# A change to a kernel

A Trainium2 kernel in raw Bass. Each change is traced through the code before it is run; then its result is given, and at the end why.

## The inputs

From the reference program:

~~~python
kernel_name = 'mk_lm_tower_d1_tok_ids512_r4_b3e938'
~~~

The reference program's inputs, by name, type and shape:

~~~text
x: int32 [32, 96]
L0_tok_emb: float32 [8000, 128]
L0_tok_Wq: float32 [128, 128]
L0_tok_bq: float32 [128]
L0_tok_Wk: float32 [128, 128]
L0_tok_bk: float32 [128]
L0_tok_Wv: float32 [128, 128]
L0_tok_bv: float32 [128]
L0_tok_attn_scale: float32 [128]
L0_tok_Wo: float32 [128, 128]
L0_tok_bo: float32 [128]
L0_tok_g1: float32 [128]
L0_tok_beta1: float32 [128]
L0_tok_W1: float32 [128, 512]
L0_tok_bf1: float32 [512]
L0_tok_W2: float32 [512, 128]
L0_tok_bf2: float32 [128]
L0_tok_g2: float32 [128]
L0_tok_beta2: float32 [128]
L0_attn_Wq: float32 [1024, 128]
L0_attn_Wk: float32 [1024, 128]
L0_attn_Wv: float32 [1024, 128]
L0_attn_Wo: float32 [128, 1024]
L0_ffn_ln1_g: float32 [128]
L0_ffn_ln1_b: float32 [128]
L0_ffn_Wr: float32 [128, 64]
L0_ffn_codebook: float32 [64, 64]
L0_ffn_W1: float32 [64, 128, 512]
L0_ffn_b1: float32 [64, 512]
L0_ffn_W2: float32 [64, 512, 128]
L0_ffn_b2: float32 [64, 128]
L0_ffn_Ws1: float32 [128, 256]
L0_ffn_bs1: float32 [256]
L0_ffn_Ws2: float32 [256, 128]
L0_ffn_bs2: float32 [128]
L0_ffn_ffln_g: float32 [128]
L0_ffn_ffln_b: float32 [128]
L0_ffn_Wf1: float32 [128, 512]
L0_ffn_bf1: float32 [512]
L0_ffn_Wf2: float32 [512, 128]
L0_ffn_bf2: float32 [128]
~~~

## The kernel

This version passes the check below. Parts that the changes do not touch are left out, as marked.

~~~python
from contextlib import ExitStack
import concourse.bass as bass
import numpy as np
from concourse import mybir
F32 = mybir.dt.float32
I32 = mybir.dt.int32
U32 = mybir.dt.uint32
ACT = mybir.ActivationFunctionType
ALU = mybir.AluOpType
AX = mybir.AxisListType
B, N, D = 32, 96, 128
G = 2
PAIRS = B // G
TN = G * N
T = B * N
VOCAB, DFF, H = 8000, 512, 8
FC = DFF // D
E, DR, TOPK, DSH = 64, 64, 2, 256
SC2 = DSH // D
TILE = 128
SLOTS = 16
ROWS_AHEAD = 8
BLOCK = 8
FIXED = 52
LEAST = 3
MOST = -(-((T * TOPK - E) // TILE + E - FIXED) // BLOCK)
MAXT = FIXED + MOST * BLOCK
RESULT_SEMS = 8
SINGLE = 4
ROWS4, TILES3 = 4, 3
NT = T // TILE
NB = NT // G
NBT = G * TILE
RELAY = BLOCK + 1
PAGES = E * T // TILE
FILLS = PAIRS
FILLS_AHEAD = 4
HALF = T // FILLS // 2
DC = D + 1
NO_ID = 8192
ROWS_FIRST = 3
QG = 4
SPLIT = 2
QM = N // (QG * SPLIT)
CQ = 3
CPB = QM // CQ
CH = G * CPB
CW = SPLIT * QG * CQ * N
TRING = 4
DEPTH = 5
VC = D + 2
EPS_TOK, EPS = 1e-6, 1e-5
SCALE = 1.0 / float(D) ** 0.5
TEMP = 0.7
SHARED = 0.25
MASKED = 1.0e30
DVE_LINKS = 14
WCOLS = 2 * DFF + FC + D
ROWS = ["bo", "g2", "beta2", "bs2", "fbf2"]
def known(value):
    return isinstance(value, int)
def wait(eng, sem, value, most=None):
    if known(value):
        if most is not None:
            value = min(value, most)
        if value <= 0:
            return
    eng.wait_ge(sem, value)
def in_turns(eng, body, loop=None):
    first, past = DEPTH, PAIRS - 1
    for n in range(-1, first):
        body(n)
    if loop is not None:
        loop.enter(first)
    with eng.Fori(first, past) as n:
        if loop is not None:
            loop.at(n)
        body(n)
    if loop is not None:
        loop.leave(past)
    for n in range(past, PAIRS + DEPTH):
        body(n)
def at(n, k, stage, *which):
    p = n - k
    if not known(p) or 0 <= p < PAIRS:
        stage(p, *which)
def program(nc, io, out):
    with ExitStack() as ctx:
        def sb(name, shape, dt=F32):
            return ctx.enter_context(nc.sbuf_tensor(name, shape, dt))
        def ps(name):
            return ctx.enter_context(nc.psum_tensor(name, [128, 512], F32))
        rows_dram = nc.dram_tensor("rows_dram", ((PAGES + 1) * TILE, DC), F32).ap()
        x_dram = nc.dram_tensor("x_dram", (T, D), F32).ap()
        eo_dram = nc.dram_tensor("eo_dram", (TOPK * T, D), F32).ap()
# ... lines 96 to 175 left out
        ysh = kept[:, 0:NT * D].rearrange("p (j n) -> p j n", j=NB)
# ... lines 177 to 179 left out
        hrow = [prT_all[:, r * DC:(r + 1) * DC] for r in range(ROWS_AHEAD)]
# ... lines 181 to 211 left out
        ttab = sb("ttab", [1, 2 * MAXT + 2], I32)
        toff = sb("toff", [TILE, ROWS_AHEAD], I32)
# ... lines 214 to 218 left out
        sh = act_h[:, :, :].rearrange("p i (c n) -> p i c n", c=SC2)
# ... lines 220 to 241 left out
        s = {n: ctx.enter_context(nc.semaphore("s_" + n)) for n in [
# ... lines 243 to 255 left out
        s_h, s_st = ([s[f"{n}{r}"] for r in range(ROWS_AHEAD)] for n in ("h", "st"))
        BANK_S = [big[1], big[0], big[2], big[0]]
        BANK_T = [big[1], big[2], big[0], big[2]]
        BANK_G = [big[0], big[1], big[2], big[0]]
        BANK_V = [big[1], big[2], big[0], big[1]]
        block = ctx.enter_context(nc.Block())
        def gate(eng, sem, value):
            eng.wait_ge(sem, value)
            eng.sem_inc(s["gate"], 1)
        def blocks_less(eng, n):
            at = MAXT + n
            return eng.value_load(ttab[0:1, at:at + 1], min_val=LEAST - n, max_val=MOST - n)
        def number(t):
            return t if known(t) else t[0] * BLOCK + (FIXED + t[1])
        def of_ring(t, size):
            return (t if known(t) else FIXED + t[1]) % size
        def uses(t, size):
            if known(t):
                return t // size + 1
            r = FIXED + t[1]
            return t[0] + len(range(r % size, FIXED, size)) + 1
        def later(t, n):
            return t + n if t + n < FIXED else (0, t + n - FIXED)
        def result_sem(j):
            return j if j < SINGLE else SINGLE + (j - SINGLE) // 2
        def next_tile(t):
            if known(t):
                return t + 1 if t + 1 < FIXED else (0, 0)
            return (t[0], t[1] + 1) if t[1] + 1 < BLOCK else (t[0] + 1, 0)
        def tile_less(t, n):
            if known(t):
                return t - n
            if t[1] >= n:
                return (t[0], t[1] - n)
            return (t[0] - 1, t[1] - n + BLOCK) if not known(t[0]) or t[0] > 0 else FIXED + t[1] - n
        def of_pair(t, p):
            return t[:, bass.ds(p * G * TOPK, G * TOPK)]
        def pair_of(t, p):
            return t[0:N, bass.ds(p, 1), :, :].rearrange("p a g d -> p (a g) d")
        @block.sync
        def _(sp):
            def load(dst, src, sem):
                sp.dma_start(dst, src).then_inc(sem, 16)
            load(tok_i[:, :], io["x"], s["ids"])
            load(ident[:, :], io["ident"], s["ld_a"])
# ... lines 301 to 321 left out
            load(wf2[:, :, :], io["L0_ffn_Wf2"].rearrange("(c p) n -> p c n", p=D), s["late"])
            sp.wait_ge(s["zeros"], 1)
            def fill(f, before=None):
                if before is not None:
                    gate(sp, s["filled"], before)
                parts = rows_dram[0:PAGES * TILE, :].rearrange("(e q r) c -> q e (r c)", e=E, r=HALF)
                for h in range(2):
                    sp.dma_start(
                        parts[bass.ds(f * 2 + h, 1), :, :].rearrange("q e (a n) -> (q e) a n", a=FILLS),
                        zeros[h * E:(h + 1) * E, 0:HALF * DC // FILLS].unsqueeze(1)
                        .to_broadcast([E, FILLS, HALF * DC // FILLS])).then_inc(s["filled"], 16)
            def store_x(p):
                gate(sp, s["res"], p + 1)
                sp.dma_start(x_dram[bass.ds(p * TN, TN), :].rearrange("(g n) d -> n g d", g=G),
                             pair_of(res, p)).then_inc(s["x_st"], 16)
            sp.wait_ge(s["x1"], 1)
            sp.dma_start(rows_dram[PAGES * TILE:, :], zeros[:, 0:DC]).then_inc(s["filled"], 16)
            for f in range(FILLS_AHEAD):
                fill(f, 32 * f + 16)
            store_x(0)
            with sp.Fori(1, FILLS - FILLS_AHEAD + 1) as p:
                store_x(p)
                fill(p + (FILLS_AHEAD - 1), 32 * (p + (FILLS_AHEAD - 1)) + 16)
            with sp.Fori(FILLS - FILLS_AHEAD + 1, PAIRS) as p:
                store_x(p)
            sp.wait_ge(s["ttab"], 1)
            def load_expert(t):
                slot = of_ring(t, SLOTS)
                e = sp.value_load(ttab[0:1, bass.ds(number(t), 1)], min_val=0, max_val=E - 1)
                sp.dma_start(wslot[:, slot, :], io["wpack"][bass.ds(e, 1), :, :]).then_inc(s_w[slot], 16)
            def next_expert(t):
                if known(t):
                    sp.wait_ge(s["eo"], t + 1)
                else:
                    gate(sp, s["eo"], number(t) + 1)
                load_expert(later(t, SLOTS) if known(t) else (t[0] + 1, t[1]))
            def load_rows(t):
                r = of_ring(t, ROWS_AHEAD)
                page = sp.value_load(ttab[0:1, bass.ds(number(t) + (MAXT + 2), 1)], min_val=0, max_val=PAGES)
                sp.dma_start(hrow[r], rows_dram.rearrange("(t p) c -> t p c", p=TILE)[bass.ds(page, 1), :, :]
                             .rearrange("a p c -> (a p) c")).then_inc(s_h[r], 16)
            def next_rows(t):
                if known(t):
                    sp.wait_ge(s["toff"], t + 1)
                else:
                    gate(sp, s["toff"], number(t) + 1)
                load_rows(later(t, ROWS_AHEAD) if known(t) else (t[0] + 1, t[1]))
            for t in range(ROWS_FIRST):
                load_expert(t)
            sp.wait_ge(s["scat"], 16 * TOPK * B)
            for t in range(ROWS_AHEAD):
                load_rows(t)
            for t in range(ROWS_FIRST, SLOTS):
                load_expert(t)
            for t in range(FIXED):
                if t == BLOCK:
                    sp.wait_ge(s["x_st"], 16 * PAIRS)
                    load(xr.rearrange("p j (g d) -> p (j g) d", g=G), x_dram.rearrange("(q r) d -> r q d", r=TILE),
                         s["x_back"])
                next_rows(t)
                if t and t - 1 + SLOTS < FIXED + BLOCK:
                    next_expert(t - 1)
            blocks = blocks_less(sp, 0)
            with sp.Fori(0, blocks - 1) as v:
                for r in range(BLOCK):
                    next_rows((v, r))
                    if r:
                        next_expert((v, r - 1))
                next_expert((v, BLOCK - 1))
            for r in range(ROWS_AHEAD):
                gate(sp, s_st[of_ring((0, r), ROWS_AHEAD)], (blocks + (uses((0, r), ROWS_AHEAD) - 1)) * 16)
            def load_results(first, past):
                load(er[:, first:past, :, :].rearrange("p a (g k) d -> p (a g) (k d)", k=TOPK),
                     eo_dram.rearrange("(q r k) d -> r q (k d)", r=TILE, k=TOPK)[:, first * G:past * G, :],
                     s[f"er{result_sem(first)}"])
            for j in range(SINGLE):
                load_results(j, j + 1)
            for j in range(SINGLE, NB, 2):
                load_results(j, j + 2)
            def store_out(p):
                gate(sp, s["of"], p + 1)
                sp.dma_start(out.rearrange("b n d -> (b n) d")[bass.ds(p * NBT, NBT), :]
                             .rearrange("(g r) d -> r g d", g=G), of[:, :, :]).then_inc(s["out"], 16)
            store_out(0)
            with sp.Fori(1, NB) as p:
                store_out(p)
            sp.wait_ge(s["out"], 16 * NB)
        @block.gpsimd
        def _(pool):
# ... lines 411 to 414 left out
            def gather_emb(pairs, sem):
                for p in pairs:
                    for g in range(G):
                        b = p * G + g
                        pool.indirect_dma_start(
                            res[0:N, p, g, :], None, io["L0_tok_emb"],
                            bass.IndirectOffsetOnAxis(ap=eidx[:, b:b + 1].bitcast(U32), axis=0),
                            bounds_check=VOCAB - 1, oob_is_err=False).then_inc(sem, 16)
            pool.wait_ge(s["ids"], 17)
# ... lines 424 to 435 left out
            def keep_x(p):
                pool.wait_ge(s["xs"], p + 1)
                pool.tensor_copy(pair_of(res, p), xs[:, :, :]).then_inc(s["kept"], 1)
            def root(p, n):
                pool.wait_ge(s["var_" + n], p + 1)
                pool.tensor_tensor(rstd[n][:, :], ve[n][:, :], neghalf[:, 0:G], ALU.pow)\
                    .then_inc(s["rstd_" + n], 1)
            def roots_h1(p):
                pool.wait_ge(s["var_h1"], p + 1)
                pool.tensor_tensor(rstd_h[:, :], ve_h[:, :], neghalf[:, :], ALU.pow).then_inc(s["rstd_h1"], 1)
            def normalise(p, k):
                pool.wait_ge(s["rs2"], 4 * p + k + 1)
                v = pr[:, 4 * k:4 * k + 4, :]
                pool.tensor_tensor(v, v, rs2[:, 4 * k:4 * k + 4].unsqueeze(2).to_broadcast([N, 4, N]),
                                   ALU.mult).then_inc(s["pn"], 1)
            def keep_rows(p):
                if not (known(p) and p == 0):
                    gate(pool, s["scat"], p * 16 * G * TOPK)
                gate(pool, s["tn"], p + 1)
                pool.tensor_copy(rows_now[:, :, 0:D].rearrange("p (g k) d -> p g k d", g=G),
                                 tn[:, :, :].unsqueeze(2).to_broadcast([N, G, TOPK, D]))
                pool.tensor_copy(rows_now[:, :, D], choice[:, bass.ds(p * G * TOPK, G * TOPK)]).then_inc(s["tid"], 1)
            def scatter_rows(p, g):
                if g == 0:
# ... lines 460 to 462 left out
                for k in range(TOPK):
                    j = g * TOPK + k
                    pool.indirect_dma_start(
                        rows_dram, bass.IndirectOffsetOnAxis(ap=slot_now[:, j:j + 1].bitcast(U32), axis=0),
                        rows_now[:, j, :], None, bounds_check=E * T - 1,
                        oob_is_err=False).then_inc(s["scat"], 16)
            def body(n):
                at(n, 2, root, "x2")
# ... lines 471 to 482 left out
            def store_rows(t):
                if known(t):
                    pool.wait_ge(s["eo"], t + 1)
                else:
                    gate(pool, s["eo"], number(t) + 1)
                r = of_ring(t, ROWS_AHEAD)
                pool.indirect_dma_start(
                    eo_dram, bass.IndirectOffsetOnAxis(ap=toff[:, r:r + 1].bitcast(U32), axis=0),
                    eo[r], None, bounds_check=TOPK * T - 1, oob_is_err=False).then_inc(s_st[r], 16)
# ... lines 492 to 497 left out
            def rstd_last(j):
                pool.wait_ge(s["fve"], j + 1)
                pool.tensor_tensor(frstd[:, :], fve[:, :], fhalf[:, :], ALU.pow).then_inc(s["frstd"], 1)
# ... lines 501 to 503 left out
        def _(act):
            act.preload_act_table(ACT.Exp)
            def tanh(p, c):
                act.wait_ge(s["add"], p * CH + c + 1)
                v = ring[c % TRING]
                act.activation(v, v, ACT.Tanh).then_inc(s["tanh"], 1)
            def xT_copy(p):
                act.wait_ge(s["xs_t"], p + 1)
                act.activation(xT[:, :], b_t[:, 0:TN], ACT.Identity).then_inc(s["xT"], 1)
            def exp1(p):
                act.wait_ge(s["nmax"], p + 1)
                for x in range(SPLIT):
                    last = act.activation(p1[:, x, :], p_score[:, x, :], ACT.Exp, bias=nmax[:, x:x + 1])
                last.then_inc(s["exp1"], 1)
            def x1T_affine(p):
                act.wait_ge(s["x1_t"], p + 1)
                act.activation(x1T[:, :], b_t[:, 0:TN], ACT.Identity, bias=beta1, scale=g1).then_inc(s["x1T"], 1)
                act.activation(x1bT[:, :], b_t[:, 0:TN], ACT.Identity, bias=b1f2[:, :], scale=g1)\
                    .then_inc(s["x1bT"], 1)
            def relu(p, k):
                act.wait_ge(s["f"], 2 * p + k + 1)
                for j in range(2):
                    c = 2 * k + j
                    last = act.activation(hid[:, c, :], [big[2], big[1]][k][:, j * TN:(j + 1) * TN], ACT.Relu,
                                          bias=bf1[:, c:c + 1])
                last.then_inc(s["f_ev"], 1)
            def xaT_copy(p):
                act.wait_ge(s["xa_t"], p + 1)
                act.activation(xaT[:, :], b_t[:, 0:TN], ACT.Identity).then_inc(s["xaT"], 1)
            def g_copy(p, k):
                act.wait_ge(s["hg"], 4 * p + k + 1)
                act.activation(gT[:, 2 * k:2 * k + 2, :].rearrange("p a n -> p (a n)"),
                               BANK_G[k][:, 0:2 * TN], ACT.Identity).then_inc(s["hg_ev"], 1)
            def vv_copy(p, k):
                act.wait_ge(s["hv"], 4 * p + k + 1)
                act.activation(vv[:, k // 2, (k % 2) * 512:(k % 2 + 1) * 512],
                               BANK_V[k][0:N, :], ACT.Identity).then_inc(s["hv_ev"], 1)
            def exp2(p, k):
                act.wait_ge(s["s2_ev"], 4 * p + k + 1)
                for j in range(4 * k, 4 * k + 4):
                    last = act.activation(pr[:, j, :], pr[:, j, :], ACT.Exp, bias=mx2[:, j:j + 1],
                                          scale=-1.0, accum_out=es2[:, j:j + 1])
                last.then_inc(s["exp2"], 1)
            def prT_copy(p, k):
                act.wait_ge(s["t2"], 4 * p + k + 1)
                act.activation(prT[:, 4 * k:4 * k + 4, :].rearrange("p a n -> p (a n)"),
                               BANK_T[k][0:N, 0:4 * N], ACT.Identity).then_inc(s["t2_ev"], 1)
            def hT_affine(p):
                act.wait_ge(s["tn_t"], p + 1)
                act.activation(hall[:, bass.ds(p, 1), :].rearrange("p a n -> p (a n)"), b_t[:, 0:TN],
                               ACT.Identity, bias=ln1_b, scale=ln1_g).then_inc(s["hT"], 1)
            def rT_copy(p):
                act.wait_ge(s["r"], p + 1)
                act.activation(rT[:, :], p_rT, ACT.Identity).then_inc(s["rT"], 1)
            def silu_shared(j):
                if j == 0:
                    act.wait_ge(s["filled"], 16 + 32 * FILLS)
                    act.preload_act_table(ACT.Silu)
                act.wait_ge(s["sh_ps"], j + 1)
                if j >= 2:
                    act.wait_ge(s["ys"], j - 1)
                for c in range(SC2):
                    last = act.activation(sh[:, j % 2, c, :], big[j % 2][:, c * NBT:(c + 1) * NBT], ACT.Silu,
                                          bias=bs1[:, c:c + 1])
                last.then_inc(s["sh"], 1)
            def silu_some(p, first, past):
                if known(p) and p == PAIRS - 1:
                    for j in range(first, past):
                        silu_shared(j)
            def body(n):
                at(n, 0, tanh, 1)
# ... lines 575 to 593 left out
                at(n, 2, g_copy, 3)
                at(n, -1, xT_copy)
                at(n, 2, vv_copy, 0)
                at(n, 0, tanh, 6)
                at(n, 2, vv_copy, 1)
                at(n, 1, x1T_affine)
                at(n, 2, vv_copy, 2)
                at(n, 2, exp2, 0)
                at(n, 0, tanh, 7)
                at(n, 1, relu, 0)
                at(n, 1, relu, 1)
                at(n, -1, tanh, 0)
                at(n, 2, exp2, 1)
            act.wait_ge(s["ld_a"], 16 * 5)
            in_turns(act, body)
            for j in range(2, NB):
                silu_shared(j)
            def silu(t):
                act.wait_ge(s["g1"], number(t) + 1)
                i, slot = of_ring(t, 2), of_ring(t, SLOTS)
                for c in range(FC):
                    last = act.activation(act_h[:, i, c * TILE:(c + 1) * TILE],
                                          big[i][:, c * TILE:(c + 1) * TILE], ACT.Silu,
                                          bias=wslot[:, slot, 2 * DFF + c:2 * DFF + c + 1])
                last.then_inc(s["silu"], 1)
            for t in range(FIXED):
                silu(t)
            blocks = blocks_less(act, 0)
            with act.Fori(0, blocks) as v:
                for r in range(BLOCK):
                    silu((v, r))
            act.wait_ge(s["gaps_t"], 1)
            act.preload_act_table(ACT.Exp)
            act.activation(gap_e[:, :], gaps_t[:, :], ACT.Exp, scale=1.0 / TEMP).then_inc(s["gap_e"], 1)
            act.preload_act_table(ACT.Silu)
            def silu_last(j):
                for c in range(FC):
                    if c % 2 == 0:
                        act.wait_ge(s["f1"], 2 * j + c // 2 + 1)
                    act.activation(fh[:, c, :], big[c // 2][:, (c % 2) * NBT:(c % 2 + 1) * NBT],
                                   ACT.Silu, bias=fbf1[:, c:c + 1]).then_inc(s["fa"], 1)
            def f_affine(j):
                act.wait_ge(s["fT_ps"], j + 1)
                act.activation(fT[:, :], b_o[:, 0:NBT], ACT.Identity, bias=ffln_b, scale=ffln_g)\
                    .then_inc(s["fT"], 1)
            def step(j):
                silu_last(j - 1)
                f_affine(j)
            f_affine(0)
            step(1)
            with act.Fori(2, NB) as j:
                step(j)
            silu_last(NB - 1)
        @block.vector
        def _(dve):
            class Chain:
                count, base, first = 0, None, 0
                def __init__(self, links):
                    self.links, self.marks = links, {}
                def link(self, ins):
                    self.count += 1
                    ins.then_inc(s["chain"], 1)
                def now(self):
                    return self.count if self.base is None else self.base + self.count
                def wait(self):
                    dve.wait_ge(s["chain"], self.now())
                def gate(self):
                    gate(dve, s["chain"], self.now())
                def mark(self, name):
                    self.marks[name] = self.now()
                def wait_for(self, name):
                    dve.wait_ge(s["chain"], self.marks[name])
                def gate_for(self, name):
                    gate(dve, s["chain"], self.marks[name])
                def enter(self, n):
                    self.start, self.first = self.count, n
                def at(self, n):
                    self.base = n * self.links + (self.start - self.first * self.links)
                    self.count = 0
                def leave(self, n):
                    assert self.count == self.links, self.count
                    self.base, self.count = None, self.start + (n - self.first) * self.links
# ... lines 676 to 690 left out
            def qk_evac(p):
                dve.wait_ge(s["qk"], p + 1)
                wait(dve, s["add"], p * CH)
                dve.tensor_scalar(qT[:, :], b_qk[:, 0:TN], bqk[:, :], None, ALU.add).then_inc(s["qk_ev"], 1)
                dve.wait_ge(s["qk_ev"], p + 1)
# ... lines 696 to 738 left out
            def v_rows(p):
                dve.wait_ge(s["vp"], p + 1)
                wait(dve, s["att"], p)
                dve.tensor_tensor(vrow[:, :, 0:D], p_vp, v_bias[:, :].unsqueeze(1).to_broadcast([N, G, D]),
                                  ALU.add).then_inc(s["vp_ev"], 1)
            def softmax1_max(p):
                dve.wait_ge(s["score"], CH * (p + 1))
                dve.tensor_reduce(nmax[:, :], p_score, AX.X, ALU.max, negate=True).then_inc(s["nmax"], 1)
            def p1T_copy(p):
                dve.wait_ge(s["p1t"], p + 1)
                dve.tensor_copy(p1T[:, :, :].rearrange("p g (x m) -> p x g m", m=QM),
                                b_t[0:N, 0:SPLIT * 128].rearrange("p (x r) -> p x r", r=32)[:, :, 0:G * QM]
                                .rearrange("p x (g m) -> p x g m", g=G)).then_inc(s["p1T"], 1)
            def stats(n, x):
                for g in range(G):
                    last = dve.bn_stats(stat[n][:, g, :], x[:, g, :])
                ch.link(last)
                ch.mark("stat_" + n)
            def means(p, n):
                ch.gate_for("stat_" + n)
                for g in range(G):
                    last = dve.bn_aggr(mv[n][:, g, :], stat[n][:, g, :])
                ch.link(last)
                ch.mark("mv_" + n)
# ... lines 763 to 771 left out
            def x1_sums(p):
                dve.wait_ge(s["att"], p + 1)
                ch.link(dve.reciprocal(rsum[:, :], p_att[:, :, D]))
                ch.mark("rsum")
            def x1_rows(p):
                dve.wait_ge(s["kept"], p + 1)
                ch.wait_for("rsum")
                for g in range(G):
                    last = dve.scalar_tensor_tensor(x1[:, g, :], p_att[:, g, 0:D], rsum[:, g:g + 1],
                                                    pair_of(res, p)[:, g, :], ALU.mult, ALU.add)
                last.then_inc(s["x1"], 1)
            def x1_stats(p):
                dve.wait_ge(s["x1"], p + 1)
                stats("x1", x1)
            def x1_norm(p):
                dve.wait_ge(s["rstd_x1"], p + 1)
                for g in range(G):
                    last = dve.tensor_scalar(x1h[:, g, :], x1[:, g, :], mv["x1"][:, g, 0:1], rstd["x1"][:, g:g + 1],
                                             ALU.subtract, ALU.mult)
                last.then_inc(s["x1h"], 1)
            def x2_stats(p):
                dve.wait_ge(s["y2"], p + 1)
                stats("x2", p_y)
            def x2_rows(p):
                ch.wait_for("mv_x2")
                for g in range(G):
                    last = dve.scalar_tensor_tensor(xg[:, g, :], p_y[:, g, :], mv["x2"][:, g, 0:1],
                                                    row["g2"][:, :], ALU.subtract, ALU.mult)
                last.then_inc(s["x2"], 1)
            def x2_norm(p):
                dve.wait_ge(s["rstd_x2"], p + 1)
                dve.wait_ge(s["x2"], p + 1)
                wait(dve, s["o_init"], p)
                for g in range(G):
                    last = dve.scalar_tensor_tensor(h0[:, g, :], xg[:, g, :], rstd["x2"][:, g:g + 1],
                                                    row["beta2"][:, :], ALU.mult, ALU.add)
                last.then_inc(s["h0_rows"], 1)
            def h0_stats(p):
                dve.wait_ge(s["h0_rows"], p + 1)
                stats("h0", h0)
            def xa_norm(p):
                dve.wait_ge(s["rstd_h0"], p + 1)
                for g in range(G):
                    last = dve.tensor_scalar(xa[:, g, :], h0[:, g, :], mv["h0"][:, g, 0:1], rstd["h0"][:, g:g + 1],
                                             ALU.subtract, ALU.mult)
                last.then_inc(s["xa"], 1)
# ... lines 818 to 827 left out
            def inv_sums(p, k):
                dve.wait_ge(s["exp2"], 4 * p + k + 1)
                dve.reciprocal(rs2[:, 4 * k:4 * k + 4], es2[:, 4 * k:4 * k + 4]).then_inc(s["rs2"], 1)
            def h1_stats(p):
                dve.wait_ge(s["o"], p + 1)
                stats("h1", p_o)
# ... lines 834 to 857 left out
            def chosen(p):
                dve.wait_ge(s["routed"], p + 1)
                ch.link(dve.tensor_copy(of_pair(topf, p).rearrange("p (g k) -> p g k", g=G), topi[:, :, 0:TOPK]))
                ch.mark("topf")
            def one_hot(p):
                ch.wait_for("topf")
                ch.link(dve.tensor_tensor(
                    oh[:, :, :, :].rearrange("p g k e -> p (g k) e"),
                    iota_e[0:N, :].unsqueeze(1).to_broadcast([N, G * TOPK, E]),
                    of_pair(topf, p).unsqueeze(2).to_broadcast([N, G * TOPK, E]), ALU.is_equal))
                ch.mark("oh")
            def both_hot(p):
                ch.wait_for("oh")
                ch.link(dve.tensor_tensor(ohs[:, :, :], oh[:, :, 0, :], oh[:, :, 1, :], ALU.add))
                ch.mark("ohs")
            def counted(p):
                ch.wait_for("ohs")
                dve.tensor_tensor(cums[:, 1, :], cums[:, 0, :], ohs[:, 0, :], ALU.add).then_inc(s["oh"], 1)
            def ranks(p):
# ... lines 877 to 885 left out
                ch.link(dve.scalar_tensor_tensor(of_pair(slotf, p), of_pair(topf, p), float(T), rank[:, :],
                                                 ALU.mult, ALU.add))
                wait(dve, s["scat"], p * 16 * G * TOPK)
                ch.wait()
                dve.tensor_scalar(slot_now[:, :], of_pair(slotf, p), 1.0, None, ALU.mult).then_inc(s["slot"], 1)
            def shared_rows(j):
                dve.wait_ge(s["ys"], j + 1)
                dve.scalar_tensor_tensor(ysh[:, j, :].rearrange("p (g d) -> p g d", g=G),
                                         [b_s, b_qk][j % 2][:, 0:NBT].rearrange("p (g d) -> p g d", g=G), SHARED,
                                         bs2q[:, :].unsqueeze(1).to_broadcast([128, G, D]), ALU.mult, ALU.add)\
                    .then_inc(s["ysh"], 1)
            def shared_some(p, first, past):
                if known(p) and p == PAIRS - 1:
                    for j in range(first, past):
                        shared_rows(j)
# ... lines 901 to 952 left out
            dve.wait_ge(s["cnt"], 1)
            ch.link(dve.tensor_scalar(cnti[:, :], b_t[0:MAXT, 0:E], float(TILE - 1), None, ALU.add))
            ch.wait()
            ch.link(dve.tensor_scalar(cnti[:, :], cnti[:, :], TILE.bit_length() - 1, None, ALU.logical_shift_right))
            ch.wait()
            ch.link(dve.tensor_copy(ntf[:, :], cnti[:, :]))
# ... lines 959 to 961 left out
            ch.wait()
            ch.link(dve.tensor_scalar(le[:, :], tend[:, :], iota_t[0:MAXT, 0:1], None, ALU.is_le))
            ch.wait()
            ch.link(dve.tensor_reduce(tcol[:, 0:1], le[:, :], AX.X, ALU.add))
# ... lines 966 to 968 left out
            ch.link(dve.tensor_scalar(tinfo[:, 0:1], tcol[:, 0:1], float(E - 1), None, ALU.min))
            ch.link(dve.tensor_tensor(tcol[:, 2:3], iota_t[0:MAXT, 0:1], tcol[:, 1:2], ALU.subtract))
            ch.link(dve.tensor_scalar(tcol[:, 4:5], tend[:, E - 1:E], float(-FIXED), None, ALU.add))
            ch.link(dve.tensor_scalar(ui[:, :], tend[:, E - 1:E], float(BLOCK - 1 - FIXED), 1.0 / BLOCK,
                                      ALU.add, ALU.mult))
            ch.wait()
            ch.link(dve.scalar_tensor_tensor(tcol[:, 3:4], tcol[:, 0:1], float(T // TILE), tcol[:, 2:3],
                                             ALU.mult, ALU.add))
            ch.wait()
            dve.tensor_scalar(tinfo[:, 3:4], tcol[:, 3:4], float(PAGES), None, ALU.min)
            ch.link(dve.tensor_copy(tcol[:, 5:6], ui[:, :]))
            ch.wait()
            ch.link(dve.scalar_tensor_tensor(tcol[:, 6:7], tcol[:, 5:6], float(-BLOCK), tcol[:, 4:5],
                                             ALU.mult, ALU.add))
            ch.wait()
            ch.link(dve.tensor_scalar(tcol[:, 7:8], tcol[:, 6:7], float(-BLOCK), None, ALU.is_le))
            ch.wait()
            ch.link(dve.tensor_scalar(tcol[:, 6:7], tcol[:, 5:6], tcol[:, 7:8], None, ALU.subtract))
            ch.wait()
            for n in range(2):
                last = dve.tensor_scalar(tinfo[:, 1 + n:2 + n], tcol[:, 6:7], float(LEAST), float(n),
                                         ALU.max, ALU.subtract)
            last.then_inc(s["tinfo"], 1)
            dve.wait_ge(s["trow"], 1)
            dve.tensor_copy(ttab[0:1, :], b_y[0:1, 0:2 * MAXT + 2]).then_inc(s["ttab"], 1)
            dve.wait_ge(s["ttab"], 1)
            for j in range(2, NB):
                shared_rows(j)
            def hb_affine(t):
                dve.wait_ge(s["tr"], number(t) + 1)
                dve.tensor_scalar(hbT[:, of_ring(t, 2), :], b_t[:, 0:TILE], ln1_g, ln1_b, ALU.mult, ALU.add)\
                    .then_inc(s["hbT"], 1)
                r = of_ring(t, ROWS_AHEAD)
                if not known(t) or t >= ROWS_AHEAD:
                    dve.wait_ge(s_st[r], (uses(t, ROWS_AHEAD) - 1) * 16)
                dve.tensor_scalar(toff[:, r:r + 1], hrow[r][:, D:DC], float(NO_ID), None, ALU.add)\
                    .then_inc(s["toff"], 1)
            def eo_copy(t):
                dve.wait_ge(s["g2"], number(t) + 1)
                r = of_ring(t, ROWS_AHEAD)
                dve.tensor_tensor(eo[r], [b_s, b_qk][of_ring(t, 2)][:, 0:D],
                                  wslot[:, of_ring(t, SLOTS), 2 * DFF + FC:], ALU.add).then_inc(s["eo"], 1)
            def take_relaid():
                dve.wait_ge(s["relaid"], 1)
                dve.tensor_copy(gaps_t[:, :].rearrange("p (m a) -> p a m", a=TILES3),
                                b_y[:, NT * TOPK:NT * (TOPK + 1)].rearrange("p (a m) -> p a m", a=TILES3))\
                    .then_inc(s["gaps_t"], 1)
            def add_fbf2(i):
                if i == 0:
                    dve.wait_ge(s["x_back"], 16)
                for j in range(3 * i, 3 * i + 3):
                    v = xr[:, j, :].rearrange("p (g d) -> p g d", g=G)
                    dve.tensor_tensor(v, v, rows["fbf2"][:, :].unsqueeze(1).to_broadcast([128, G, D]), ALU.add)
            for t in range(FIXED):
                hb_affine(t)
                if t >= 2:
                    eo_copy(t - 2)
                if t == RELAY + 2:
                    take_relaid()
                if RELAY + 4 <= t < RELAY + 8:
                    add_fbf2(t - RELAY - 4)
            blocks = blocks_less(dve, 0)
            for r in range(BLOCK):
                hb_affine((0, r))
                eo_copy(tile_less((0, r), 2))
            with dve.Fori(1, blocks) as v:
                for r in range(BLOCK):
                    hb_affine((v, r))
                    eo_copy(tile_less((v, r), 2))
            last = blocks_less(dve, 1)
            eo_copy((last, BLOCK - 2))
            eo_copy((last, BLOCK - 1))
            dve.wait_ge(s["gap_e"], 1)
            ch.link(dve.tensor_scalar(gaps_t[:, :], gap_e[:, :], 1.0, None, ALU.add))
            ch.wait()
            ch.link(dve.reciprocal(wts[:, :, 0], gaps_t[:, :]))
            ch.wait()
            ch.link(dve.tensor_tensor(wts[:, :, 1], gap_e[:, :], wts[:, :, 0], ALU.mult))
            ch.wait()
            def mixture(j):
                dve.wait_ge(s[f"er{result_sem(j)}"], 16)
                for k, (src, dst) in enumerate([(ysh[:, j, :].rearrange("p (g d) -> p g d", g=G), hm1), (hm1, hm)]):
                    for g in range(G):
                        last = dve.scalar_tensor_tensor(dst[:, g, :], er[:, j, TOPK * g + k, :],
                                                        wts[:, G * j + g, k:k + 1], src[:, g, :], ALU.mult, ALU.add)
                    ch.link(last)
                    ch.wait()
                for g in range(G):
                    last = dve.bn_stats(fstat[:, g, :], hm[:, g, :])
                ch.link(last)
                ch.gate()
                for g in range(G):
                    last = dve.bn_aggr(fmv[:, g, :], fstat[:, g, :])
# ... lines 1062 to 1073 left out
            def output(j):
                dve.wait_ge(s["f2"], j + 1)
                if j:
                    dve.wait_ge(s["out"], 16 * j)
                for g in range(G):
                    last = dve.tensor_tensor(of[:, g, :], [b_s, b_qk][g][:, 0:D], rh[j % 2][:, g, :], ALU.add)
                last.then_inc(s["of"], 1)
            for j in range(NB):
                mixture(j)
                if j:
# ... lines 1084 to 1087 left out
        def _(pe):
# ... lines 1089 to 1103 left out
            def xs_turn(p):
                pe.wait_ge(s["xs"], p + 1)
                for g in range(G):
                    last = pe.transpose(b_t[:, g * N:(g + 1) * N], xs[:, g, :], ident[0:N, 0:N])
                last.then_inc(s["xs_t"], 1)
            def qk(p):
                pe.wait_ge(s["xT"], p + 1)
                wait(pe, s["add"], p * CH)
                for i in range(2):
                    last = pe.matmul(b_qk[:, i * TN:(i + 1) * TN], wqk[:, i, :], xT[:, :], start=True, stop=True)
                last.then_inc(s["qk"], 1)
            def setup(p):
                if not (known(p) and p == 0):
                    return
                pe.wait_ge(s["ld_b"], 16 * (2 + len(ROWS)))
                pe.matmul(big[0][:, 0:D], wvT[:, :], wo[:, :], start=True, stop=True)
                pe.matmul(big[0][0:N, D:2 * D], bv_all[:, :], wo[:, :], start=True, stop=True)\
                    .then_inc(s["setup_mm"], 1)
            def v_rows(p):
                if known(p) and p == 0:
                    pe.wait_ge(s["setup"], 1)
                wait(pe, s["routed"], p - 3)
                wait(pe, s["x1"], p)
                for g in range(G):
                    last = pe.matmul(p_vp[:, g, :], xT[:, g * N:(g + 1) * N], wvo[:, :], start=True, stop=True)
                last.then_inc(s["vp"], 1)
# ... lines 1130 to 1142 left out
            def p1_turn(p):
                pe.wait_ge(s["exp1"], p + 1)
                wait(pe, s["hT"], p - 2)
                for x in range(SPLIT):
                    last = pe.transpose(b_t[0:N, x * 128:(x + 1) * 128], p1[:, x, :], ident[:, :])
                last.then_inc(s["p1t"], 1)
            def attend1(p):
                pe.wait_ge(s["p1T"], p + 1)
                pe.wait_ge(s["vp_ev"], p + 1)
                wait(pe, s["x2"], p)
                wait(pe, s["rT"], p - 2)
                for g in range(G):
                    last = pe.matmul(p_att[:, g, :], p1T[:, g, :], vrow[:, g, :], start=True, stop=True)
                last.then_inc(s["att"], 1)
            def x1_turn(p):
                pe.wait_ge(s["x1h"], p + 1)
                wait(pe, s["xT"], p + 3, PAIRS)
                for g in range(G):
                    last = pe.transpose(b_t[:, g * N:(g + 1) * N], x1h[:, g, :], ident[0:N, 0:N])
                last.then_inc(s["x1_t"], 1)
# ... lines 1163 to 1187 left out
            def xa_turn(p):
                pe.wait_ge(s["xa"], p + 1)
                for g in range(G):
                    last = pe.transpose(b_t[:, g * N:(g + 1) * N], xa[:, g, :], ident[0:N, 0:N])
                last.then_inc(s["xa_t"], 1)
# ... lines 1193 to 1207 left out
            def heads_v(p, k):
                if k < 3:
                    pe.wait_ge(s["hg_ev"], 4 * p + 2 + k)
                else:
                    pe.wait_ge(s["t2_ev"], 4 * p + 1)
                g = k // 2
                pe.matmul(BANK_V[k][0:N, :], xaT[:, g * N:(g + 1) * N],
                          vo[:, (k % 2) * 512:(k % 2 + 1) * 512], start=True, stop=True).then_inc(s["hv"], 1)
# ... lines 1216 to 1240 left out
            def o_begin(p):
                wait(pe, s["res"], p)
                pe.matmul(b_o[0:N, 0:G * D], ident[0:N, 0:N], h0[:, :, :].rearrange("p g d -> p (g d)"),
                          start=True, stop=False).then_inc(s["o_init"], 1)
# ... lines 1245 to 1253 left out
            def tn_turn(p):
                pe.wait_ge(s["tn"], p + 1)
                for g in range(G):
                    last = pe.transpose(b_t[:, g * N:(g + 1) * N], tn[:, g, :], ident[0:N, 0:N])
                last.then_inc(s["tn_t"], 1)
            def router(p):
                pe.wait_ge(s["hT"], p + 1)
                wait(pe, s["x2"], p + 3, PAIRS)
                pe.matmul(p_rT, wr[:, :], hall[:, bass.ds(p, 1), :].rearrange("p a n -> p (a n)"),
                          start=True, stop=True).then_inc(s["r"], 1)
            def logits(p):
                pe.wait_ge(s["rT"], p + 1)
                for g in range(G):
                    last = pe.matmul(p_lg[:, g, :], rT[:, g * N:(g + 1) * N], cbT[:, :], start=True, stop=True)
                last.then_inc(s["lg"], 1)
            def ranks(p):
                pe.wait_ge(s["oh"], p + 1)
                wait(pe, s["vp_ev"], p + 5, PAIRS)
                pe.matmul(p_ranks, tri[:, :], ohs[:, :, :].rearrange("p g e -> p (g e)"), start=True, stop=False)
                pe.matmul(p_ranks, ones[:, 0:N], cums[:, :, :].rearrange("p g e -> p (g e)"),
                          start=False, stop=True).then_inc(s["rank_ps"], 1)
            hall_t = hall[:, :, :].rearrange("p a n -> p (a n)")
            def shared1(j):
                if j >= 2:
                    pe.wait_ge(s["sh"], j - 1)
                for c in range(SC2):
                    last = pe.matmul(big[j % 2][:, c * NBT:(c + 1) * NBT], ws1[:, c * D:(c + 1) * D],
                                     hall_t[:, j * NBT:(j + 1) * NBT], start=True, stop=True)
                last.then_inc(s["sh_ps"], 1)
            def shared2(j):
                pe.wait_ge(s["sh"], j + 1)
                if j >= 2:
                    pe.wait_ge(s["ysh"], j - 1)
                for g in range(G):
                    for c in range(SC2):
                        last = pe.matmul([b_s, b_qk][j % 2][:, g * D:(g + 1) * D],
                                         sh[:, j % 2, c, g * TILE:(g + 1) * TILE], ws2[:, c, :],
                                         start=(c == 0), stop=(c == SC2 - 1))
                last.then_inc(s["ys"], 1)
            def shared_some(p, *stages):
                if known(p) and p == PAIRS - 1:
                    for stage, j in stages:
                        stage(j)
# ... lines 1297 to 1344 left out
            in_turns(pe, body)
            shared1(3)
            pe.wait_ge(s["slot"], PAIRS)
            pe.matmul(b_t[0:MAXT, 0:E], ones[:, 0:MAXT], cum, start=True, stop=True).then_inc(s["cnt"], 1)
            shared2(2)
            shared1(4)
            shared2(3)
            pe.wait_ge(s["tinfo"], 1)
            for c, at_col in ((0, 0), (3, MAXT + 2)):
                pe.matmul(b_y[0:1, at_col:at_col + MAXT], tinfo[:, c:c + 1], ident[0:MAXT, 0:MAXT],
                          start=True, stop=True)
            for i in range(2):
                last = pe.matmul(b_y[0:1, MAXT + i:MAXT + i + 1], tinfo[:, 1 + i:2 + i],
                                 ident[0:MAXT, 0:1], start=True, stop=True)
            last.then_inc(s["trow"], 1)
            for j in range(5, NB):
                shared1(j)
                shared2(j - 1)
            shared2(NB - 1)
            def relay():
                pe.wait_ge(s["slot"], PAIRS)
                apart = gaps[:, :].rearrange("p (m b) -> p m b", b=ROWS4)
                m = NT // TILES3
                for a in range(TILES3):
                    for b in (a, a + 1):
                        eye = shift_eye[:, N + a * TILE - b * N:N + a * TILE - b * N + TILE]
                        last = pe.matmul(b_y[:, NT * TOPK + a * m:NT * TOPK + (a + 1) * m], eye, apart[:, :, b],
                                         start=(b == a), stop=(b > a))
                last.then_inc(s["relaid"], 1)
            def tile_turn(t):
                if not known(t) or t > 0:
                    pe.wait_ge(s["hbT"], number(t))
                r = of_ring(t, ROWS_AHEAD)
                pe.wait_ge(s_h[r], 16 * uses(t, ROWS_AHEAD))
                pe.transpose(b_t[:, 0:TILE], hrow[r][:, 0:D], ident[:, :]).then_inc(s["tr"], 1)
            def expert1(t):
                slot = of_ring(t, SLOTS)
                pe.wait_ge(s["hbT"], number(t) + 1)
                pe.wait_ge(s_w[slot], 16 * uses(t, SLOTS))
                for c in range(FC):
                    last = pe.matmul(big[of_ring(t, 2)][:, c * TILE:(c + 1) * TILE],
                                     wslot[:, slot, c * D:(c + 1) * D],
                                     hbT[:, of_ring(t, 2), :], start=True, stop=True)
                last.then_inc(s["g1"], 1)
            def expert2(t):
                pe.wait_ge(s["silu"], number(t) + 1)
                if not known(t) or t >= 2:
                    pe.wait_ge(s["eo"], number(t) - 1)
                slot = of_ring(t, SLOTS)
                for c in range(FC):
                    last = pe.matmul([b_s, b_qk][of_ring(t, 2)][:, 0:D],
                                     act_h[:, of_ring(t, 2), c * TILE:(c + 1) * TILE],
                                     wslot[:, slot, DFF + c * D:DFF + (c + 1) * D],
                                     start=(c == 0), stop=(c == FC - 1))
                last.then_inc(s["g2"], 1)
            def block(v, more=True):
                for r in range(BLOCK):
                    expert1((v, r))
                    if more or r < BLOCK - 1:
                        tile_turn(next_tile((v, r)))
                    expert2(tile_less((v, r), 1))
            tile_turn(0)
            pe.wait_ge(s["sh"], NB)
            pe.wait_ge(s["ysh"], NB)
            for t in range(FIXED):
                expert1(t)
                tile_turn(next_tile(t))
                if t:
                    expert2(t - 1)
                if t == RELAY:
                    relay()
            blocks = blocks_less(pe, 0)
            block(0)
            with pe.Fori(1, blocks - 1) as v:
                block(v)
            last = blocks_less(pe, 1)
            block(last, more=False)
            expert2((last, BLOCK - 1))
            def f_turn(j):
                pe.wait_ge(s["fn"], j + 1)
                for g in range(G):
                    last = pe.transpose(b_o[:, g * TILE:(g + 1) * TILE], fn[:, g, :], ident[:, :])
                last.then_inc(s["fT_ps"], 1)
            def last1(j):
                pe.wait_ge(s["fT"], j + 1)
                if not (known(j) and j == 0):
                    pe.wait_ge(s["fa"], FC * j)
                for c in range(FC):
                    last = pe.matmul(big[c // 2][:, (c % 2) * NBT:(c % 2 + 1) * NBT], wf1[:, c * D:(c + 1) * D],
                                     fT[:, :], start=True, stop=True)
                    if c % 2:
                        last.then_inc(s["f1"], 1)
            def last2(j):
                if not (known(j) and j == 0):
                    pe.wait_ge(s["of"], j)
                for c in range(FC):
                    pe.wait_ge(s["fa"], FC * j + c + 1)
                    for g in range(G):
                        last = pe.matmul([b_s, b_qk][g][:, 0:D], fh[:, c, g * TILE:(g + 1) * TILE], wf2[:, c, :],
                                         start=(c == 0), stop=(c == FC - 1))
                last.then_inc(s["f2"], 1)
            pe.wait_ge(s["eo"], blocks * BLOCK + FIXED)
            pe.sem_inc(s["gate"], 1)
            f_turn(0)
            def step(j):
                last1(j - 1)
                last2(j - 1)
                f_turn(j)
            step(1)
            with pe.Fori(2, NB) as j:
                step(j)
            last1(NB - 1)
            last2(NB - 1)
def _inputs(inputs):
    f = {k: np.ascontiguousarray(np.asarray(v)) for k, v in inputs.items()}
    a = {}
    a["x"] = np.ascontiguousarray(f["x"].T)
    a["L0_tok_emb"] = f["L0_tok_emb"]
    for n in ["L0_tok_Wq", "L0_tok_Wk", "L0_tok_Wo", "L0_tok_W1", "L0_tok_W2", "L0_ffn_Wr",
# ... lines 1464 to 1492 left out
def kernel(**inputs):
# ... lines 1494 to 1497 left out
    io = {n: nc.dram_tensor("in_" + n, a.shape, mybir.dt.from_np(a.dtype), kind="ExternalInput").ap()
          for n, a in arrays.items()}
    out = nc.dram_tensor("out", (B, N, D), F32, kind="ExternalOutput").ap()
# ... lines 1501 to 1504 left out
~~~

## The check

Each version is built for the chip and then run in the instruction-level simulator with its race detector on. The run must end, and the outputs must be finite and agree with the reference within bounds. A version can fail by a data race, a semaphore race, a deadlock, NaN or inf, wrong values, a read of memory that it has not written, or a refusal by the build. The simulator fills memory that was never written with NaN and refuses most reads of bytes that still belong to an earlier tile.

## Change 1, to the kernel above

~~~diff
--- before.py
+++ after.py
@@ -38,7 +38,7 @@
 HALF = T // FILLS // 2
 DC = D + 1
 NO_ID = 8192
-ROWS_FIRST = 3
+SHARED_LATE = 4
 QG = 4
 SPLIT = 2
 QM = N // (QG * SPLIT)
@@ -355,39 +355,19 @@
                 else:
                     gate(sp, s["eo"], number(t) + 1)
                 load_expert(later(t, SLOTS) if known(t) else (t[0] + 1, t[1]))
-            def load_rows(t):
-                r = of_ring(t, ROWS_AHEAD)
-                page = sp.value_load(ttab[0:1, bass.ds(number(t) + (MAXT + 2), 1)], min_val=0, max_val=PAGES)
-                sp.dma_start(hrow[r], rows_dram.rearrange("(t p) c -> t p c", p=TILE)[bass.ds(page, 1), :, :]
-                             .rearrange("a p c -> (a p) c")).then_inc(s_h[r], 16)
-            def next_rows(t):
-                if known(t):
-                    sp.wait_ge(s["toff"], t + 1)
-                else:
-                    gate(sp, s["toff"], number(t) + 1)
-                load_rows(later(t, ROWS_AHEAD) if known(t) else (t[0] + 1, t[1]))
-            for t in range(ROWS_FIRST):
-                load_expert(t)
-            sp.wait_ge(s["scat"], 16 * TOPK * B)
-            for t in range(ROWS_AHEAD):
-                load_rows(t)
-            for t in range(ROWS_FIRST, SLOTS):
+            for t in range(SLOTS):
                 load_expert(t)
             for t in range(FIXED):
                 if t == BLOCK:
                     sp.wait_ge(s["x_st"], 16 * PAIRS)
                     load(xr.rearrange("p j (g d) -> p (j g) d", g=G), x_dram.rearrange("(q r) d -> r q d", r=TILE),
                          s["x_back"])
-                next_rows(t)
-                if t and t - 1 + SLOTS < FIXED + BLOCK:
-                    next_expert(t - 1)
+                if t + SLOTS < FIXED + BLOCK:
+                    next_expert(t)
             blocks = blocks_less(sp, 0)
             with sp.Fori(0, blocks - 1) as v:
                 for r in range(BLOCK):
-                    next_rows((v, r))
-                    if r:
-                        next_expert((v, r - 1))
-                next_expert((v, BLOCK - 1))
+                    next_expert((v, r))
             for r in range(ROWS_AHEAD):
                 gate(sp, s_st[of_ring((0, r), ROWS_AHEAD)], (blocks + (uses((0, r), ROWS_AHEAD) - 1)) * 16)
             def load_results(first, past):
@@ -606,7 +586,24 @@
                 at(n, 2, exp2, 1)
             act.wait_ge(s["ld_a"], 16 * 5)
             in_turns(act, body)
-            for j in range(2, NB):
+            def load_rows(t):
+                r = of_ring(t, ROWS_AHEAD)
+                page = act.value_load(ttab[0:1, bass.ds(number(t) + (MAXT + 2), 1)], min_val=0, max_val=PAGES)
+                act.dma_start(hrow[r], rows_dram.rearrange("(t p) c -> t p c", p=TILE)[bass.ds(page, 1), :, :]
+                             .rearrange("a p c -> (a p) c")).then_inc(s_h[r], 16)
+            def next_rows(t):
+                if known(t):
+                    act.wait_ge(s["toff"], t + 1)
+                else:
+                    gate(act, s["toff"], number(t) + 1)
+                load_rows(later(t, ROWS_AHEAD) if known(t) else (t[0] + 1, t[1]))
+            for j in range(2, 5):
+                silu_shared(j)
+            act.wait_ge(s["scat"], 16 * TOPK * B)
+            act.wait_ge(s["ttab"], 1)
+            for t in range(ROWS_AHEAD):
+                load_rows(t)
+            for j in range(5, NB - SHARED_LATE):
                 silu_shared(j)
             def silu(t):
                 act.wait_ge(s["g1"], number(t) + 1)
@@ -618,10 +615,17 @@
                 last.then_inc(s["silu"], 1)
             for t in range(FIXED):
                 silu(t)
+                next_rows(t)
             blocks = blocks_less(act, 0)
-            with act.Fori(0, blocks) as v:
+            with act.Fori(0, blocks - 1) as v:
                 for r in range(BLOCK):
                     silu((v, r))
+                    next_rows((v, r))
+            last = blocks_less(act, 1)
+            for r in range(BLOCK):
+                silu((last, r))
+            for j in range(NB - SHARED_LATE, NB):
+                silu_shared(j)
             act.wait_ge(s["gaps_t"], 1)
             act.preload_act_table(ACT.Exp)
             act.activation(gap_e[:, :], gaps_t[:, :], ACT.Exp, scale=1.0 / TEMP).then_inc(s["gap_e"], 1)
@@ -992,7 +996,7 @@
             dve.wait_ge(s["trow"], 1)
             dve.tensor_copy(ttab[0:1, :], b_y[0:1, 0:2 * MAXT + 2]).then_inc(s["ttab"], 1)
             dve.wait_ge(s["ttab"], 1)
-            for j in range(2, NB):
+            for j in range(2, NB - SHARED_LATE):
                 shared_rows(j)
             def hb_affine(t):
                 dve.wait_ge(s["tr"], number(t) + 1)
@@ -1038,6 +1042,8 @@
             last = blocks_less(dve, 1)
             eo_copy((last, BLOCK - 2))
             eo_copy((last, BLOCK - 1))
+            for j in range(NB - SHARED_LATE, NB):
+                shared_rows(j)
             dve.wait_ge(s["gap_e"], 1)
             ch.link(dve.tensor_scalar(gaps_t[:, :], gap_e[:, :], 1.0, None, ALU.add))
             ch.wait()
@@ -1357,10 +1363,10 @@
                 last = pe.matmul(b_y[0:1, MAXT + i:MAXT + i + 1], tinfo[:, 1 + i:2 + i],
                                  ident[0:MAXT, 0:1], start=True, stop=True)
             last.then_inc(s["trow"], 1)
-            for j in range(5, NB):
+            for j in range(5, NB - SHARED_LATE):
                 shared1(j)
                 shared2(j - 1)
-            shared2(NB - 1)
+            shared2(NB - SHARED_LATE - 1)
             def relay():
                 pe.wait_ge(s["slot"], PAIRS)
                 apart = gaps[:, :].rearrange("p (m b) -> p m b", b=ROWS4)
@@ -1404,8 +1410,8 @@
                         tile_turn(next_tile((v, r)))
                     expert2(tile_less((v, r), 1))
             tile_turn(0)
-            pe.wait_ge(s["sh"], NB)
-            pe.wait_ge(s["ysh"], NB)
+            pe.wait_ge(s["sh"], NB - SHARED_LATE)
+            pe.wait_ge(s["ysh"], NB - SHARED_LATE)
             for t in range(FIXED):
                 expert1(t)
                 tile_turn(next_tile(t))
@@ -1445,6 +1451,12 @@
                 last.then_inc(s["f2"], 1)
             pe.wait_ge(s["eo"], blocks * BLOCK + FIXED)
             pe.sem_inc(s["gate"], 1)
+            shared1(NB - SHARED_LATE)
+            for j in range(NB - SHARED_LATE + 1, NB):
+                shared1(j)
+                shared2(j - 1)
+            shared2(NB - 1)
+            pe.wait_ge(s["ysh"], NB)
             f_turn(0)
             def step(j):
                 last1(j - 1)
~~~

### Trace

1. Hunks in order.
- `ROWS_FIRST` goes and `SHARED_LATE = 4` comes. NT = 24, NB = 12, so NB − SHARED_LATE = 8.
- Sync: `load_rows`, `next_rows` and the `scat` wait leave. All 16 `load_expert` run at once, and `next_expert(t)` replaces `next_expert(t - 1)`. Touches `wslot`, `s_w`, `eo`.
- Scalar, first hunk: `load_rows`/`next_rows` are now issued here. `silu_shared` runs 2..4, then the waits on `scat` and `ttab`, 8 row loads, then `silu_shared` 5..7. Touches `hrow`, `ttab`, `rows_dram`, `s_h`, `toff`.
- Scalar, second hunk: `next_rows` follows each `silu`, the last block is peeled, and `silu_shared` 8..11 comes last. Touches `sh` (a view of `act_h`) and `big[0/1]`.
- Vector: `shared_rows` 2..7 early, 8..11 after the last `eo_copy`. Touches `ysh`, `b_s`, `b_qk`.
- Tensor: early shared work ends at j = 7, the waits become `sh`, `ysh` ≥ 8, and shared 8..11 run before `f_turn(0)`. Touches `hall`, `big`, `b_s`, `b_qk`.

2. Expert loads on sync. The condition was t − 1 + 16 < 60 for t in 1..51, giving `next_expert(0..43)`. It is now t + 16 < 60, again 0..43. The loop gives (v, 0..7) as before, so the `s_w` counts are unchanged. Each reload still sits behind `eo` ≥ t + 1. The dropped `scat` wait guarded only `rows_dram` reads, and that wait moved with them.

3. Early deadlock on scalar? `act.wait_ge(s["ttab"], 1)` needs `trow`. Before `trow` the tensor engine runs `shared1(3)`, `shared2(2)`, `shared1(4)`, `shared2(3)`, which need at most `sh` ≥ 4, that is `silu_shared(3)`. `silu_shared(4)` needs `sh_ps` ≥ 5 and `ys` ≥ 3, both given before the `tinfo` wait. `shared2(3)` needs `ysh` ≥ 2, from `shared_rows(0..1)` inside the turns. `scat` = 16·2·32 = 1024 comes from the scatters of the turns, which need nothing later from scalar. After `ttab`, `silu_shared(5)` needs `shared1(5)` (`sh` ≥ 4) and `ys` ≥ 4, both met. No cycle forms.

4. Row counts. Loads: 8 first, then `next_rows(0..51)` loading tiles 8..51 and (0, 0..7), then (v + 1, r) for v up to blocks − 2. That is every tile once, as on sync. For (0,0): ring (52 % 8) = 4, `uses` = 0 + len(range(4, 52, 8)) + 1 = 7, matching tiles 4, 12, …, 44, 52. `blocks_less(act, 1)` has the same form as on vector and tensor. A plain DMA from the ACT queue is legal per the Trainium skill page "DMA: Bandwidth & Descriptors".

5. Cycle in the expert loop? `next_rows(t)` waits `toff` ≥ t + 1. `hb_affine(t)` gives it after `tr` ≥ t + 1 and, for t ≥ 8, after `s_st[r]` from `store_rows(t - 8)`, which needs `eo_copy(t - 8)` and so `silu(t - 8)`. All lie behind `silu(t)`. `tile_turn(t + 8)` needs the load issued after `silu(t)`, which needs only `expert1(t)`. The chain points backward throughout.

6. Is `hrow[r]` overwritten while read? Its readers are the transpose in `tile_turn(t)` and the `toff` instruction. `toff` increments on that instruction, and vector waited `tr` ≥ t + 1 first. `act.wait_ge(s["toff"], t + 1)` closes both. For the first 8 loads, `hrow` lies in `prT_all`, written by `prT_copy` and read by the tensor engine in the turns. `ttab` ≥ 1 follows `trow`, a matmul after those turns, so the `ttab` wait covers it. `sh` is a view of `act_h`, a different name from `hrow`.

7. Late `shared1(8)` into `big[0]`. The last reader is `silu` of the last tiles. `pe.wait_ge(s["eo"], blocks * BLOCK + FIXED)` implies the last `g2`, hence the last `silu`. The same wait covers the last `eo_copy` reads of `b_s`/`b_qk` before `shared2(8)`. `silu_shared(8)` writes `sh[:, 0]` after `sh_ps` ≥ 9, which follows that `eo` wait, so the `expert2` reads of `act_h` are complete. For j = 9: `shared1(9)` waits `sh` ≥ 8, `shared2(8)` waits `sh` ≥ 9 and `ysh` ≥ 7. For j = 11: `shared1(11)` waits `sh` ≥ 10, `silu_shared(11)` waits `ys` ≥ 10, `shared2(11)` waits `ysh` ≥ 10. All are met in order. `last1(0)` and `last2(0)` follow `pe.wait_ge(s["ysh"], NB)`. The Silu table is still loaded, since the Exp preload comes afterward.

8. Are `hall` columns 8·256..12·256 still intact when the late `shared1` reads them? In the passing code every `shared1` finished before the expert phase, so later writers could reuse those bytes. The allocations of `hall`, `er`, `xr`, `eo`, `wslot`, `fh` are left out (within lines 96 to 241). What is printed: aliasing is practised (`ysh` in `kept`, `hrow` in `prT_all`, `sh` in `act_h`). `hall` holds 3072 columns, `xr` 12·256 = 3072, and `er` 12·4·128 = 6144.

9. Two later writers matter. The `xr` load comes at t == 8, after `next_expert(7)` waited `eo` ≥ 8. Its delay to t == BLOCK fits a buffer that is busy until the shared phase ends. `x_st` ≥ 256 was reachable long before, because sync issued every `store_x` ahead of `ttab`. Either `hall` or the buffer `res` could be that host, and the printed lines do not decide. The `load_results` writes into `er` wait only on `s_st`, that is on the last `eo`, the same event that releases `shared1(8)`. Nothing printed orders these DMAs against the late reads of `hall`, `ws1`, `ws2`, the late writes of `ysh`, or `sh`. If the names are disjoint there is no fault.

10. `ysh` written late and read by `mixture`. `shared_rows(11)` increments `ysh`, but vector never waits on `ysh` itself. The Trainium skill page "VectorE: DVE Perf Modes" warns that a same-engine read after write needs a semaphore or an intervening op. Between them stand three linked instructions, each followed by `ch.wait()`. These wait on later vector instructions; "PSUM — Partial Sum Buffer" states the vector queue is strict FIFO. In addition `output(0)` waits `f2`, which follows the tensor engine's `ysh` ≥ 12, though the order in lines 1084 to 1087 is left out. The intervening waited ops close the read. On scalar, the `gap_e` activation now follows `silu_shared(11)`, which needs nothing from vector beyond `shared_rows(8..)`, placed before `dve.wait_ge(s["gap_e"], 1)`; no cycle.

11. Weighing. The counts agree, no wait cycle forms, and the PSUM and `act_h` reuse is closed by the `eo` wait. No printed line shows a fault. The riskiest new access is the late read of `hall` in `shared1(8..11)`: its write is ordered by the `hT` waits in `router`, and no printed line overwrites it under that name. The residual risk is an alias with `xr` or `er` in the lines left out, which would be a data race or wrong values. On the printed lines the forecast is a pass.

Verdict before the run: it passes the check (chance of passing: 60 in 100).

### Result

The version passed the check. It also gave the right result on a Trainium2 chip.

## Why change 1 passed

A near version deadlocked:

~~~text
DeadlockException: Deadlock detected!
simulate(): machine quiescent with 6 timeline(s) still parked — deadlock:
  Core 0: DVE waits for PE, PE waits for ACT, ACT waits for DVE.
  The program has branches, so an instruction said to be still to come may never run.
  Core 0: DVE is stuck at I-5585 (TensorCopy, kernel.py:995): s_trow (Sem187) is 0 and must be >= 1. PE I-8254 (Matmult, kernel.py:1361) would add 1, but comes 15 instructions after I-8236, where PE is stuck.
[cut]
~~~

From that version to this one:

~~~diff
--- before.py
+++ after.py
@@ -598,9 +598,11 @@
                     gate(act, s["toff"], number(t) + 1)
                 load_rows(later(t, ROWS_AHEAD) if known(t) else (t[0] + 1, t[1]))
+            for j in range(2, 5):
+                silu_shared(j)
             act.wait_ge(s["scat"], 16 * TOPK * B)
             act.wait_ge(s["ttab"], 1)
             for t in range(ROWS_AHEAD):
                 load_rows(t)
-            for j in range(2, NB - SHARED_LATE):
+            for j in range(5, NB - SHARED_LATE):
                 silu_shared(j)
             def silu(t):
~~~

The tightest place is the new `act.wait_ge(s["ttab"], 1)` on scalar. `ttab` comes from a vector copy that waits `trow` ≥ 1, and the tensor engine issues `shared2(2)`, `shared1(4)` and `shared2(3)` before the matmuls that give `trow`. `shared2(2)` waits `sh` ≥ 3, which only `silu_shared(2)` gives; `shared2(3)` waits `sh` ≥ 4, from `silu_shared(3)`.

The rule comes from the code: each engine runs its stream in order, so every increment from scalar that `ttab` depends on must stand above scalar's wait on `ttab`. The loop `for j in range(2, 5): silu_shared(j)` above the wait keeps it. Its own needs, at most `sh_ps` ≥ 5 and `ys` ≥ 3, come from `shared1(4)` and `shared2(2)`, both ahead of `trow`.

The near version put `silu_shared(2)` below the wait. The message gives the cycle: DVE at I-5585 waits for `s_trow`, PE is stuck at I-8236 ahead of I-8254, and ACT waits for DVE. I-8236 is likely in `shared2(2)`, waiting `sh` ≥ 3 with `sh` at 2; the ACT wait is likely the one on `ttab`. The original kernel had no `ttab` wait on scalar ahead of `silu_shared`; sync held it. The passing version also gave the right result on a chip.

The trace in hindsight. Step 3 decided it: it found that the tensor engine needs `sh` ≥ 4, `silu_shared(3)`, before `trow`, and that this stands above the `ttab` wait, which is the cycle the near version hit. Steps 8 and 9 rested on left-out allocations: the sizes 3072, 3072 and 6144 were inferred from views, and the host buffer of `xr` was a guess. Step 3 took `shared_rows(0..1)` inside the turns from a left-out `body`, and step 10 left the order of `output` open. The pass with the race detector on, and the right result on a chip, settle the alias doubt of steps 8, 9 and 11 for these inputs.

To carry over. When a wait moves with its DMAs from the sync queue onto a compute engine's stream, list every increment that the awaited semaphore depends on through the other engines, and check that the ones this engine gives stand above the wait.
